# A change to a kernel

A Trainium2 kernel in raw Bass. Each change is traced through the code before it is run; then its result is given, and at the end why.

## The inputs

From the reference program:

~~~python
kernel_name = 'mk_gnn_preln_d4_gnn_r32_650ca6'
~~~

The reference program's inputs, by name, type and shape:

~~~text
x: float32 [3125, 128]
src: int32 [100000]
dst: int32 [100000]
L0_gnn_W1: float32 [128, 256]
L0_gnn_b1: float32 [256]
L0_gnn_W2: float32 [256, 128]
L0_gnn_b2: float32 [128]
L0_gnn_eps: float32 []
L1_gnn_W1: float32 [128, 128]
L1_gnn_b1: float32 [128]
L1_gnn_W2: float32 [128, 128]
L1_gnn_b2: float32 [128]
L2_gnn_W1: float32 [4, 128, 128]
L2_gnn_b1: float32 [4, 128]
L2_gnn_W2: float32 [4, 128, 128]
L2_gnn_b2: float32 [4, 128]
L2_gnn_gamma: float32 [4, 128]
L2_gnn_beta: float32 [4, 128]
L3_gnn_l1_w: float32 [3, 128, 128]
L3_gnn_l1_b: float32 [3, 128]
L3_gnn_bn_gamma: float32 [384]
L3_gnn_bn_beta: float32 [384]
L3_gnn_l2_w: float32 [3, 384, 128]
L3_gnn_l2_b: float32 [3, 128]
L3_gnn_fp_w: float32 [384, 128]
L3_gnn_fp_b: float32 [128]
~~~

## The kernel

This version passes the check below. Parts that the changes do not touch are left out, as marked.

~~~python
from contextlib import ExitStack
import concourse.bass as bass
from concourse import mybir
F32 = mybir.dt.float32
BF16 = mybir.dt.bfloat16
F16 = mybir.dt.float16
I32 = mybir.dt.int32
ALU = mybir.AluOpType
ACT = mybir.ActivationFunctionType
AX = mybir.AxisListType
P = 128
CH = 128
GC = 2
# ... lines 14 to 17 left out
GW = 20
EPS = 1e-5
PAD_SRC = -10000000
class Line:
# ... lines 22 to 26 left out
    def sync(self):
        self.eng.wait_ge(self.sem, self.off + self.n)
    def loop(self, times, per):
        start, off = self.n, self.off
        with self.eng.Fori(0, times) as i:
            self.off = off + i * per
            yield i
            assert self.n - start == per, (self.n - start, per)
        self.off, self.n = off, start + times * per
def divisor(n, most):
    return max(d for d in range(1, most + 1) if n % d == 0)
def build(nc, a, out):
# ... lines 39 to 41 left out
    PN = divisor(N, P)
    NT = N // PN
    assert NT % 4 == 1 and NT % 5 == 0
    NB = NT // 5
    BT = 5
    HT = (NT - 1) // 2
# ... lines 48 to 50 left out
    QG = divisor(G, P)
    KR = G // QG
    NCH = G * GC
    STEPS = G // (2 * HG)
    NTP = NT + NT % 2
    REST = WIN - 1
    KWP = NTP + REST * NT
    assert REST * NT <= 512 and KWP % 2 == 0 and NT * WIN < 2048
    AW = N + WIN
# ... lines 60 to 63 left out
    HC = HG * GC
    assert (2 * HC) % RING == 0 and HC >= RING + HG and HC % 2 == 0 and NCH % 2 == 0
    LAYERS = a["L2_gnn_W1"].shape[0]
    FW = P + 2
    X0 = P
# ... lines 69 to 74 stand in the diff
        def sb(name, shape, dt):
            return ctx.enter_context(nc.sbuf_tensor(name, shape, dt))
        def sem(name):
            return ctx.enter_context(nc.semaphore(name))
        def dram(name, shape, dt):
# ... lines 80 to 86 left out
        ADJ = sb("ADJ", [P, NT, AW], BF16)
        HPb = sb("HPb", [P, max(NT * 2 * FW, RING * OHW + 2 * HC * P + NT * GW, 8 * RW, 60 * P)], BF16)[:, :]
        XRf = sb("XRf", [P, max(NT * P, RW + SRW + KWP // 2 + 8 + P // 2 + GW * NT // 2 + FTW)], F32)[:, :]
        Zf = sb("Zf", [P, max(NT * P, 3 * NCH + (NCH + HC) // 2, 25 * P)], F32)[:, :]
        HP = HPb[:, 0:NT * 2 * FW].bitcast(F16).rearrange("p (t q f) -> p t q f", t=NT, q=2)
        XR = XRf[:, 0:NT * P].rearrange("p (t f) -> p t f", t=NT)
        Zn = Zf[:, 0:NT * P].rearrange("p (t f) -> p t f", t=NT)
        WB = sb("WB", [P, max(4 * P + 6 * NT, 3 * P + 18 * NT)], F32)
        STATS = WB[:, 3 * P:3 * P + 18 * NT].rearrange("p (q t c) -> p q t c", q=3, c=6)
        LNS = WB[:, 4 * P:4 * P + 6 * NT].rearrange("p (t c) -> p t c", c=6)
        BB = sb("BB", [P, P], F32)
        IDF = sb("IDF", [P, P], F32)
        IDB = sb("IDB", [P, P], BF16)
# ... lines 100 to 107 stand in the diff
        B_L0 = sb("B_L0", [P, 2], F32)
        B_L1 = sb("B_L1", [P, 1], F32)
        B_L2 = sb("B_L2", [P, 4, LAYERS], F32)
        B_L3 = sb("B_L3", [P, 4, 3], F32)
        Q_B1, Q_B2, Q_GA, Q_BE = range(4)
        R_B1, R_GA, R_BE, R_B2 = range(4)
        LOT = sb("LOT", [P, P], BF16)
        LOX = sb("LOX", [P, P], BF16)
        ROW = sb("ROW", [1, P], F32)
        PS = ctx.enter_context(nc.psum_tensor("PS", [P, 8, 512], F32))
# ... lines 118 to 124 left out
        DIL = small(NT)
# ... lines 126 to 128 left out
        RS = small(NT)
# ... lines 130 to 136 left out
        CF = small(1)
        BND = small(3)
        BNM = small(2)
# ... lines 140 to 147 left out
        HPf = HPb.bitcast(F32)
# ... lines 149 to 160 left out
        OHK = [HPb[:, k * OHW:k * OHW + KWP] for k in range(RING)]
        c0 = RING * OHW
        OHP = [HPb[:, c0 + k * HC * P:c0 + (k + 1) * HC * P].rearrange("p (n c) -> p n c", c=HC) for k in range(2)]
        OHG = [HPb[:, c0 + k * P:c0 + (k + 1) * P] for k in range(2)]
        c0 += 2 * HC * P
# ... lines 166 to 171 stand in the diff
        lo_d = dram("lo_d", [P, NT, AW], BF16)
        y_d = dram("y_d", [3, P, N], F32)
        q1_d = dram("q1_d", [NT, PN, P], F32)
        AG = [PS[:, 0, :], PS[:, 1, :]]
        TP, P1, P2, P3 = (PS[:, b, :] for b in (2, 3, 4, 5))
# ... lines 177 to 190 left out
        s_goh, s_gox, s_gline, s_glo = (sem("s_g" + n) for n in ("oh", "ox", "line", "lo"))
        s_lol, s_lox, s_lom, s_lod, s_loc = (sem("s_lo" + n) for n in "lxmdc")
# ... lines 193 to 195 left out
        ev = {p: {n: sem(f"{p}_{n}") for n in ("agg red hi hp " + more).split()}
              for p, more in PHASES.items()}
        s_ln = [[sem(f"ln{k}_{m}") for m in range(5)] for k in range(4)]
        s_soft, s_sc = sem("s_soft"), [sem(f"s_sc{m}") for m in range(6)]
        s_bn = {n: sem("bn_" + n) for n in ("var", "sd", "ab", "rel", "tr", "w")}
        s_wt, s_ones = sem("s_wt"), sem("s_ones")
        s_at = {n: sem("at_" + n) for n in ("tr", "act", "dve")}
# ... lines 203 to 442 left out
        def quick_build(role, e):
# ... lines 444 to 526 left out
            if role == "act":
# ... lines 528 to 534 left out
                with e.Fori(0, STEPS) as i:
                    for m in range(2 * HG):
# ... lines 537 to 542 left out
                        to = ADJ[0:PN, :, bass.ds(vals[g] + 1, REST)]
# ... lines 544 to 547 left out
        def general_build(role, e):
            KV = GW * NT
            ACC = PS[:, 0, 0:KV]
            if role == "dve":
# ... lines 552 to 562 left out
                for w in line.loop(GWN, 3):
# ... lines 564 to 573 left out
                    acc = ACC[0:PN].rearrange("p (d t) -> p t d", t=NT)
                    hi = ADJ[0:PN, :, bass.ds(w * GW, GW)]
# ... lines 576 to 579 left out
            if role == "pe":
                def product(w, c, k, first, last):
                    e.wait_ge(s_goh, (w * NCH + c + 1) * 2 + 2)
                    e.matmul(ACC, OHG[k], OHK[k][:, 0:KV], start=first, stop=last,
                             skip_group_check=True).then_inc(s_gox, 1)
# ... lines 585 to 598 left out
        def remainders(e):
            def bring(tiles0, count, turned):
                with e.Fori(0, count) as l:
                    with e.Fori(0, NT) as j:
                        with e.Fori(0, NT) as t:
                            e.wait_ge(s_lom, (tiles0 + l * NT + j) * NT + t + 1)
                            src = lo_d[0:PN, bass.ds(j, 1), bass.ds(t * PN, P)] if turned else \
                                lo_d[0:PN, bass.ds(t, 1), bass.ds(j * PN, P)]
                            e.dma_start(LOT[0:PN, :], src.rearrange("p o d -> p (o d)")).then_inc(s_lol, 16)
            e.wait_ge(s_glo, 16 * (GWN + 1))
            bring(0, 3 + LAYERS, False)
            e.wait_ge(s_lom, (3 + LAYERS) * NT * NT + 1)
            with e.Fori(0, NT) as t:
                with e.Fori(0, NT) as b:
                    m = t * NT + b
                    blk = lo_d[0:PN, bass.ds(t, 1), bass.ds(b * PN, PN)].rearrange("p o d -> p (o d)")
                    e.dma_start(LOX[0:PN, 0:PN], blk).then_inc(s_lod, 16)
                    e.wait_ge(s_loc, m + 1)
                    e.sem_inc(s_null, 1)
                    e.dma_start(blk, LOT[0:PN, 0:PN]).then_inc(s_lod, 16)
                    e.wait_ge(s_lod, (m + 1) * 32)
            bring((3 + LAYERS) * NT, 4, True)
        def layers(role, e, general):
# ... lines 622 to 629 left out
            lo_at = [0]
            if dve:
# ... lines 632 to 635 left out
                e.tensor_tensor(diag, diag, ones, ALU.add).then_inc(s_adj, 1)
                last = ADJ[0:PN, NT - 1, (NT - 1) * PN:NT * PN]
                e.tensor_tensor(last, last, IDB[0:PN, 0:PN], ALU.add).then_inc(s_adj, 1)
            def stats_of(j):
                return e.bn_stats(LNS[0:PN, bass.ds(j, 1), :].rearrange("p o c -> p (o c)"), tile_of(XR, j))
# ... lines 641 to 654 stand in the diff
                me, ve, mo, vo = (LNS[0:PN, :, c] for c in (1, 2, 4, 5))
                mean, var = MV[0:PN, :, 0], MV[0:PN, :, 1]
                line(e.tensor_tensor(mean, me, mo, ALU.add))
                line(e.tensor_tensor(TMP[0:PN], me, mo, ALU.subtract))
                line(e.tensor_tensor(var, ve, vo, ALU.add))
# ... lines 660 to 679 left out
                for b in range(NB + 1):
                    if b < NB:
                        for m in range(MINE):
                            j = b * BT + m
                            line(e.tensor_scalar(Zn[0:PN, j, :], XR[0:PN, j, :], RS[0:PN, j:j + 1],
                                                 NBI[0:PN, j:j + 1], ALU.mult, ALU.add))
                        line.sync()
# ... lines 687 to 693 stand in the diff
                e.wait_ge(stats, 1)
                e.activation(SDV[0:PN], MV[0:PN, :, 1], ACT.Sqrt, bias=EPSC[0:PN]).then_inc(sd, 1)
            def normalize_rest(k, ph):
                stats, sd, z, rs, za = s_ln[k]
                e.wait_ge(rs, 1)
                for b in range(NB):
                    for m in range(MINE, BT):
                        j = b * BT + m
                        e.activation(Zn[0:PN, j, :], XR[0:PN, j, :], ACT.Relu, bias=NBI[0:PN, j:j + 1],
# ... lines 703 to 724 stand in the diff
                line.sync()
                line(e.tensor_tensor(TMP[0:PN], v, hi, ALU.subtract))
                line.sync()
                line(e.tensor_scalar(lo, TMP[0:PN], LOW, None, ALU.mult))
                line.sync()
            def tiles(ph, base, post, per=None):
                if per:
                    loop = line.loop(HT, 2 * per)
                    for i in loop:
                        for k in range(2):
                            post(i * 2 + k, k, base + i * 2 + k + 1)
                else:
                    with e.Fori(0, HT) as i:
# ... lines 738 to 768 stand in the diff
                            lhs = ADJ[0:PN, t, bass.ds(j * PN, P)]
                        mm = e.matmul(AG[k][:, 0:2 * width], lhs, HP[0:PN, t, :, 0:width], start=(t == 0),
                                      stop=(t == NT - 1), skip_group_check=general)
                    if general:
                        with e.Fori(0, NT) as t:
                            m = (lo0 + base + j) * NT + t
                            e.wait_ge(s_lol, (m + 1) * 16)
                            mm = e.matmul(AG[k][:, 0:2 * width], LOT[0:PN, :],
                                          HP[0:PN, bass.ds(t, 1), :, 0:width].rearrange("p o q f -> p (o q) f"),
                                          start=False, stop=True, skip_group_check=True)
                            mm.then_inc(s_lom, 1)
                        e.wait_ge(s_lom, (lo0 + base + j + 1) * NT + 1)
                        e.sem_inc(E_["agg"], 1)
                    else:
# ... lines 783 to 792 stand in the diff
                    stages(NT - 1, 0, base + NT, q)
            def tile_of(X, j):
                return X[0:PN, bass.ds(j, 1), :].rearrange("p o f -> p (o f)")
            def parts_sum(E_, k, n, to, width=P, scale=None, factor=1.0, plus=None):
                done(E_["agg"], n)
                step, width = width, min(width, to.shape[1])
                to = to[:, 0:width]
                hi, lo = AG[k][0:PN, 0:width], AG[k][0:PN, step:step + width]
# ... lines 801 to 815 left out
            def z_of(j):
                return Zf[0:PN, bass.ds(j * P, P)]
            s0w, s1w = ST[0:PN, 0, :], ST[0:PN, 1, :]
            s0, s1 = s0w[:, 0:P], s1w[:, 0:P]
            E0 = ev["L0"]
# ... lines 821 to 827 stand in the diff
                line(e.memset(HP[0:PN, :, 0, X0], 1.0))
                line(e.memset(HP[0:PN, :, 1, X0], 0.0))
                line.sync()
                e.sem_inc(s_ones, 1)
# ... lines 832 to 836 left out
            if dve:
                def post(j, k, n):
                    line(e.tensor_scalar(s1, z_of(j), EPSL[0:PN], None, ALU.mult))
                    line.sync()
                    done(E0["tr"], n - 1)
                    done(E0["agg"], n)
                    line(e.tensor_copy(DEG[0:PN, bass.ds(j, 1)], AG[k][0:PN, X0:X0 + 1]))
                    parts_sum(E0, k, n, s0, X0 + 1, plus=s1).then_inc(E0["red"], 1)
                def late(j, k, n):
                    done(E0["d2"], n)
                    done(E0["red"], n if isinstance(j, int) else n + 1)
                    line(e.tensor_tensor(s1, P2[0:PN, 0:P], BB[0:PN, :], ALU.add))
                    line.sync()
                    line(e.tensor_scalar(z_of(j), s1, 0.0, None, ALU.max))
                    line.sync()
                    e.tensor_reduce(MX[0:PN, bass.ds(j, 1)], z_of(j), AX.X, ALU.max, negate=True)\
                     .then_inc(E0["z"], 1)
                    line(e.tensor_tensor(tile_of(XR, j), tile_of(XR, j), z_of(j), ALU.add))
                    line.sync()
                    line(stats_of(j))
                paired(0, post, late, 3, 4)
                line.sync()
            if act:
                e.wait_ge(s_w, 16 * N_CONST)
                def post(j, k, n):
                    done(E0["tr"], n)
                    e.copy(SF[:, 0, 0:PN], TP[:, 0:PN]).then_inc(E0["cf"], 1)
                    done(E0["d1"], n)
                    done(E0["d2"], n - 1)
                    for m in range(2):
                        e.activation(SG[:, m, 0:PN], P1[:, m * P:m * P + PN], ACT.Relu, bias=B_L0[:, m:m + 1])\
                         .then_inc(E0["rg"], 1)
                def late(j, k, n):
                    done(E0["z"], n)
                    e.wait_ge(E0["ex"], n)
                    settle()
                    e.activation(SF[0:PN, 1, :], z_of(j), ACT.Exp, bias=MX[0:PN, bass.ds(j, 1)],
                                 accum_out=SE[0:PN, bass.ds(j, 1)]).then_inc(E0["ex"], 1)
                paired(0, post, late)
            if pe:
                def stages(j, k, n, q):
# ... lines 878 to 880 left out
                    if q == 1:
                        done(E0["cf"], n)
                        for m in range(2):
                            mm = e.matmul(P1[:, m * P:m * P + PN], WB[:, m * P:(m + 1) * P], SF[:, 0, 0:PN],
                                          start=True, stop=True)
                        mm.then_inc(E0["d1"], 1)
                    if q == 2:
                        done(E0["rg"], n * 2)
                        done(E0["z"], n - 1)
                        for m in range(2):
                            mm = e.matmul(P2[0:PN, 0:P], SG[:, m, 0:PN], WB[:, (2 + m) * P:(3 + m) * P],
                                          start=(m == 0), stop=(m == 1))
                        mm.then_inc(E0["d2"], 1)
                def first():
# ... lines 895 to 924 left out
            if dve:
                def post(j, k, n):
                    done(E1["tr"], n - 1)
                    parts_sum(E1, k, n, s0, P, (di(j), di(j))).then_inc(E1["red"], 1)
                def late(j, k, n):
                    done(E1["d2"], n)
                    e.tensor_scalar(z_of(j), P2[0:PN, 0:P], di(j), None, ALU.mult).then_inc(E1["z"], 1)
                paired(0, post, late, 1, 0)
            if act:
                def post(j, k, n):
                    done(E1["tr"], n)
                    e.copy(SF[:, 0, 0:PN], TP[:, 0:PN]).then_inc(E1["cf"], 1)
                    done(E1["d1"], n)
                    done(E1["d2"], n - 1)
                    e.activation(SG[:, 0, 0:PN], P1[:, 0:PN], ACT.Relu, bias=B_L1[:, :]).then_inc(E1["rg"], 1)
                tiles("L1a", 0, post)
            if pe:
                def stages(j, k, n, q):
# ... lines 943 to 949 left out
                    if q == 2:
                        done(E1["rg"], n)
                        done(E1["z"], n - 1)
                        e.matmul(P2[0:PN, 0:P], SG[:, 0, 0:PN], WL1[:, 1], start=True, stop=True)\
                         .then_inc(E1["d2"], 1)
                aggregate("L1a", 0, P, False, 0, stages, lambda: e.wait_ge(s_sc[4], 1))
# ... lines 956 to 958 left out
            if dve:
                def post(j, k, n):
                    parts_sum(E1b, k, n, s1, P, (di(j), di(j))).then_inc(E1b["red"], 1)
                    done(E1b["red"], n)
                    xj = tile_of(XR, j)
                    line(e.tensor_tensor(s0, s1, INV[0:PN], ALU.mult))
                    line(e.tensor_tensor(xj, xj, WL1[0:PN, 2], ALU.add))
                    line.sync()
                    line(e.tensor_tensor(xj, xj, s0, ALU.add))
                    line.sync()
                    line(stats_of(j))
# ... lines 970 to 974 left out
            E2 = ev["L2"]
            layer_norm(2, "L2")
            if sp:
                done(E0["d2"], NT)
                with e.Fori(0, LAYERS) as l:
                    done(s_bn["w"], l)
                    e.dma_start(WB[:, 0:P], a["L2_gnn_W1"][bass.ds(l, 1)].rearrange("o p n -> (o p) n"))\
                     .then_inc(s_wt, 16)
                    e.dma_start(WB[:, P:2 * P], a["L2_gnn_W2"][bass.ds(l, 1)].rearrange("o p n -> (o p) n"))\
                     .then_inc(s_wt, 16)
            def bias2(q, l):
                return B_L2[:, q, bass.ds(l, 1)]
            def zc_of(j):
                return Zf[:, bass.ds(j * PN, PN)]
            def turned_block(b):
                return RB[b % 2][0:PN, 0:BT * P].rearrange("p (t f) -> p t f", f=P)
            if dve:
# ... lines 992 to 994 left out
                line(e.scalar_tensor_tensor(out=SDV[:, 0:LAYERS], in0=SDV[:, 0:LAYERS], scalar=N ** 0.5,
                                            in1=RS[:, 0:LAYERS], op0=ALU.mult, op1=ALU.add))
                line.sync()
                line(e.tensor_scalar(SDV[:, 0:LAYERS], SDV[:, 0:LAYERS], 1 / TOP, 1e-30, ALU.mult, ALU.max))
# ... lines 999 to 1024 stand in the diff
                    line(e.reciprocal(BNR, BNS))
                    line.sync()
                    line(e.tensor_tensor(BNA[:, 0:1], BNR, bias2(Q_GA, l), ALU.mult))
                    line.sync()
# ... lines 1029 to 1039 left out
                    for b in range(NB):
                        n = (l + 1) * NB + b + 1
                        if last:
                            e.wait_ge(s_bn["tr"], n - NB)
                            xb = XR[0:PN, b * BT:(b + 1) * BT, :]
                            line(e.tensor_tensor(xb, xb, turned_block(b), ALU.add))
                            line.sync()
                            e.sem_inc(E2["hp"], 1)
# ... lines 1048 to 1066 stand in the diff
                    def relu(b):
                        zb = Zf[:, b * BT * PN:(b + 1) * BT * PN]
                        e.activation(zb, zb, ACT.Relu, bias=BNB[:, 0:1], scale=BNA[:, 0:1]).then_inc(s_bn["rel"], 1)
                    relu(0)
                    for b in range(NB):
                        if b + 1 < NB:
# ... lines 1073 to 1096 stand in the diff
                        if b >= 2:
                            done(E2["hp"], (l + 1) * NB + b - 1)
                        for m in range(BT):
                            c = (b * BT + m) * PN
# ... lines 1101 to 1173 stand in the diff
            Q1T = [HPf[:, (27 + k) * P:(28 + k) * P] for k in range(2)]
            L2R = Zf[:, 0:9 * P].rearrange("p (j g n) -> p j g n", j=3, g=3)
            L2T = Zf[:, 9 * P:18 * P].rearrange("p (j g n) -> p j g n", j=3, g=3)
            BBR, FP, FB = Zf[:, 18 * P:21 * P], Zf[:, 21 * P:24 * P], Zf[:, 24 * P:25 * P]
            VZ, CZ = Zf[:, 0:9 * P], BBR
            VA, BR, CA = Zf[:, 9 * P:15 * P], Zf[:, 15 * P:18 * P], Zf[:, 21 * P:23 * P]
# ... lines 1180 to 1186 stand in the diff
                e.dma_start(BB[0:1, :], a["L3_gnn_l1_b"][1:2]).then_inc(s_wt, 16)
                def post(j, k, n):
                    e.wait_ge(E3["z"], n * 2 + 1)
                    e.dma_start(y_d[1][:, bass.ds(j * PN, PN)], SG[:, 0, 0:PN]).then_inc(s_y, 16)
                    e.dma_start(y_d[0][:, bass.ds(j * PN, PN)], SG[:, 1, 0:PN]).then_inc(s_y, 16)
                tiles("L3a", 0, post)
                e.wait_ge(E3["d1"], NT + 1)
                e.dma_start(BB[0:1, :], a["L3_gnn_l1_b"][2:3]).then_inc(s_wt, 16)
# ... lines 1195 to 1201 left out
                def post(j, k, n):
                    e.wait_ge(E3b["z"], n + 1)
                    e.dma_start(y_d[2][:, bass.ds(j * PN, PN)], SG[:, 0, 0:PN]).then_inc(s_y, 16)
                tiles("L3b", 0, post)
            wt0 = 32 * LAYERS
            def mix_dve(E_, first):
                yb = 0 if first else 32 * NT
                def early(j, k, n):
# ... lines 1210 to 1215 left out
                    e.sem_inc(E_["red"], 1)
# ... lines 1217 to 1221 left out
                def late(j, k, n):
# ... lines 1223 to 1232 left out
                    for r, src, bias, q in outs:
                        e.bn_stats(STATS[:, q, bass.ds(j, 1), :].rearrange("p o c -> p (o c)"), SG[:, r, 0:PN])\
                         .then_inc(E_["z"], 1)
                return early, late, 5 if first else 2, 2 if first else 1
            def mix_act(E_, first):
                def post(j, k, n):
                    done(E_["tr"], n)
                    done(E_["d1"], n - 1)
                    e.copy(SF[:, 0, 0:PN], TP[:, 0:PN]).then_inc(E_["cf"], 1)
                    if first:
                        e.copy(SF[:, 1, 0:PN], TP[:, P:P + PN]).then_inc(E_["cf"], 1)
                    e.copy(ROW[0:1, 0:PN], TP[0:1, 2 * P:2 * P + PN]).then_inc(E_["cf"], 1)
                return post
            def mix_pe(E_, first, wq):
                per = 3 if first else 2
                def stages(j, k, n, q):
                    if q == 0:
# ... lines 1250 to 1253 left out
                        e.matmul(TP[0:1, 2 * P:2 * P + PN], s0w[:, X0:X0 + 1], IDF[0:PN, 0:PN], start=True, stop=True)\
                         .then_inc(E_["tr"], 1)
                    if q == 2:
# ... lines 1257 to 1259 left out
                        mm = e.matmul(P1[:, 0:PN], BB[0:1, :], ROW[0:1, 0:PN], start=False, stop=True)
                        if first:
                            mm = e.matmul(P1[:, P:P + PN], WB[:, 0:P], SF[:, 1, 0:PN], start=True, stop=True)
                        mm.then_inc(E_["d1"], 1)
                return stages
# ... lines 1265 to 1280 stand in the diff
            split("L3b", lambda: done(E3["z"], 2 * NT))
            if dve:
                line(e.tensor_copy(MX[0:PN], TMP[0:PN]))
                line.sync()
                extra_column(MX[0:PN])
# ... lines 1286 to 1289 left out
            if pe:
                def first():
                    e.wait_ge(s_rt, 2)
                    e.wait_ge(s_wt, wt0 + 48)
                def turn_weights():
                    e.wait_ge(s_vw, 80)
                    for j in range(3):
                        for g in range(3):
                            mm = e.transpose(PS[:, 4 + j, g * P:(g + 1) * P], L2R[:, j, g, :], IDF[:, :])
                        mm.then_inc(s_vt, 1)
# ... lines 1300 to 1309 left out
            if act:
                for j in range(3):
                    e.wait_ge(s_vt, j + 1)
                    line(e.copy(L2T[:, j].rearrange("p g n -> p (g n)"), PS[:, 4 + j, 0:3 * P]))
                    line(e.activation(BBR[:, j * P:(j + 1) * P], IDF[:, :], ACT.Identity,
                                      bias=B_L3[:, R_B2, j:j + 1], scale=0.0))
                    line.sync()
                    e.sem_inc(s_vc, 1)
                for j in range(3):
                    e.wait_ge(s_vm, j + 1)
                    bank = (7, 4, 5)[j]
                    e.copy(VZ.rearrange("p (g j n) -> p g j n", g=3, j=3)[:, :, j, :],
                           PS[:, bank, 0:3 * P].rearrange("p (g n) -> p g n", g=3)).then_inc(s_vv, 1)
                    e.copy(CZ[:, j * P:(j + 1) * P], PS[:, bank, 3 * P:4 * P]).then_inc(s_vv, 1)
            if dve:
# ... lines 1325 to 1366 left out
                scale = CA[:, 0:P].rearrange("p (o n) -> p o n", o=1).broadcast_to([P, 2, P])
# ... lines 1368 to 1408 left out
                def post(j, k, n):
                    e.wait_ge(s_yl[k], (j - k) * 4 + 16)
                    for q in range(3):
                        yt = YT[k][:, q, 0:PN]
                        ins = e.activation(yt, yt, ACT.Relu, bias=BNB[:, q:q + 1], scale=BNA[:, q:q + 1])
                        ins.then_inc(s_vr, 1)
# ... lines 1415 to 1423 left out
                def post(j, k, n):
                    e.wait_ge(s_vr, n * 3 + 1)
                    e.wait_ge(s_vd, n)
                    for q in range(3):
                        mm = e.matmul((P1, P2)[k % 2][0:PN, 0:3 * P], YT[k][:, q, 0:PN], VW[:, q * 3 * P:(q + 1) * 3 * P],
                                      start=(q == 0), stop=(q == 2))
                    mm.then_inc(s_vq, 1)
# ... lines 1431 to 1453 left out
                def post(j, k, n):
                    done(Ec["z"], n - 1)
                    e.dma_start(SG[0:PN, 0, :], q1_d[bass.ds(j, 1)].rearrange("o p f -> (o p) f"))\
                     .then_inc(s_q1l, 16)
                tiles("L3c", 0, post)
                def post(j, k, n):
                    done(Ed["z"], n)
                    e.dma_start(out[bass.ds(j * PN, PN)], s1).then_inc(s_out, 16)
# ... lines 1462 to 1464 left out
                def post(j, k, n):
                    line(parts_sum(Ec, k, n, s1))
                    line.sync()
                    e.sem_inc(Ec["red"], 1)
                    e.wait_ge(s_q1l, n * 16 + 1)
                    line(e.scalar_tensor_tensor(out=s0, in0=s1, scalar=di(j), in1=SG[0:PN, 0, :], op0=ALU.mult,
                                                op1=ALU.add))
                    line.sync()
                    line(e.tensor_scalar(z_of(j), s0, di(j), LOW, ALU.mult, ALU.mult))
                    line.sync()
                    e.sem_inc(Ec["z"], 1)
# ... lines 1476 to 1481 left out
                def post(j, k, n):
                    line(parts_sum(Ed, k, n, s0))
                    line.sync()
                    e.sem_inc(Ed["red"], 1)
                    e.wait_ge(s_out, (n - 1) * 16 + 1)
                    line(e.scalar_tensor_tensor(out=s1, in0=s0, scalar=di(j), in1=INV[0:PN], op0=ALU.mult,
                                                op1=ALU.mult))
                    line.sync()
                    line(e.tensor_tensor(s1, s1, tile_of(XR, j), ALU.add))
                    line.sync()
                    e.sem_inc(Ed["z"], 1)
# ... lines 1493 to 1533 left out
~~~

## The check

Each version is built for the chip and then run in the instruction-level simulator with its race detector on. The run must end, and the outputs must be finite and agree with the reference within bounds. A version can fail by a data race, a semaphore race, a deadlock, NaN or inf, wrong values, a read of memory that it has not written, or a refusal by the build. The simulator fills memory that was never written with NaN and refuses most reads of bytes that still belong to an earlier tile.

## Change 1, to the kernel above

~~~diff
--- before.py
+++ after.py
@@ -69,6 +69,15 @@
     LOW = 2048.0
     TOP = 16384.0
     SPREAD = 32.0
+    SPANS, j0 = [], 0
+    while j0 < NT:
+        left = NT - j0
+        n = 4 if left > 5 else (left + 1) // 2 if left > 2 else left
+        SPANS.append((j0, n))
+        j0 += n
+    NC = len(SPANS)
+    TURN = ((0, 8, "act"), (8, 8, "dve"), (16, 8, "act"), (24, 1, "dve"))
+    assert NT == 25
     assert (E + N) * P ** 0.5 / SPREAD < 60000
     ctx = ExitStack()
     with ctx:
@@ -100,8 +109,9 @@
         WL1 = sb("WL1", [P, 3, P], F32)
         INV = sb("INV", [P, P], F32)
         ST = sb("ST", [P, 2, FW], F32)
-        SF = sb("SF", [P, 2, P], F32)
-        SG = sb("SG", [P, 2, P], F32)
+        SFG = sb("SFG", [P, 4, P], F32)
+        SF, SG = SFG[:, 0:2, :], SFG[:, 2:4, :]
+        HID = SFG[:, :, :].rearrange("p q n -> p (q n)")[:, 0:4 * PN]
         SMW = 12 * NT + 24
         SM = sb("SM", [P, SMW], F32)
         FL = sb("FL", [P, 4], I32)
@@ -166,6 +176,7 @@
         LOB = HPb[:, c0:c0 + NT * GW].rearrange("p (t d) -> p t d", t=NT)
         KT, PT, KGT = (Zf[:, k * NCH:(k + 1) * NCH] for k in range(3))
         PTH = Zf[:, 3 * NCH:3 * NCH + (NCH + HC) // 2].bitcast(F16)
+        GAT = HPf[:, NT * FW:NT * FW + 4 * PN]
         XIN = HPf[:, 0:NT * P].rearrange("p (t f) -> p t f", t=NT)
         IOC = XRf[:, RW:RW + HC * P // 2].bitcast(F16).rearrange("p (n c) -> p n c", c=HC)
         base_d = dram("base_d", [G + 1], I32)
@@ -641,14 +652,17 @@
             def block(b):
                 t = slice(b * BT, (b + 1) * BT) if isinstance(b, int) else bass.ds(b * BT, BT)
                 return Zn[0:PN, t, :], HP[0:PN, t, 0, 0:P], HP[0:PN, t, 1, 0:P]
-            def high_part(E_, b, z=None):
+            ONE_SUM = ("L2",)
+            def high_part(ph, b, z=None):
                 zb, hi, lo = block(b)
-                e.activation(hi, zb if z is None else z, ACT.Copy, scale=1 / LOW).then_inc(E_["hi"], 1)
-            def low_part(E_, b, n, z=None):
-                done(E_["hi"], n)
+                e.activation(hi, zb if z is None else z, ACT.Copy, scale=1.0 if ph in ONE_SUM else 1 / LOW)\
+                 .then_inc(ev[ph]["hi"], 1)
+            def low_part(ph, b, n, z=None):
+                done(ev[ph]["hi"], n)
                 zb, hi, lo = block(b)
-                e.scalar_tensor_tensor(out=lo, in0=hi, scalar=-LOW, in1=zb if z is None else z,
-                                       op0=ALU.mult, op1=ALU.add).then_inc(E_["hp"], 1)
+                e.scalar_tensor_tensor(out=lo, in0=hi, scalar=-1.0 if ph in ONE_SUM else -LOW,
+                                       in1=zb if z is None else z, op0=ALU.mult, op1=ALU.add)\
+                 .then_inc(ev[ph]["hp"], 1)
             MINE = 3
             def normalize(k, weight=None, ph=None):
                 stats, sd, z, rs, za = s_ln[k]
@@ -687,7 +701,7 @@
                         zb = Zn[0:PN, b * BT:b * BT + MINE, :]
                         e.tensor_scalar(zb, zb, 0.0, None, ALU.max).then_inc(z, 1)
                     if b and ph:
-                        low_part(ev[ph], b - 1, b)
+                        low_part(ph, b - 1, b)
                 e.wait_ge(z, NB)
             def deviation(k):
                 stats, sd, z, rs, za = s_ln[k]
@@ -703,22 +717,25 @@
                                      scale=RS[0:PN, j:j + 1]).then_inc(za, 1)
                     e.wait_ge(za, (b + 1) * (BT - MINE))
                     e.wait_ge(z, b + 1)
-                    high_part(ev[ph], b)
-            def layer_norm(k, ph, weight=None):
+                    high_part(ph, b)
+            def layer_norm(k, ph, weight=None, between=None):
                 if dve:
                     normalize(k, weight, ph)
                 if act:
                     deviation(k)
+                if between and (act or dve):
+                    between()
+                if act:
                     normalize_rest(k, ph)
             def split(ph, wait_z):
                 if act:
                     wait_z()
                     for b in range(NB):
-                        high_part(ev[ph], b)
+                        high_part(ph, b)
                 if dve:
                     wait_z()
                     for b in range(NB):
-                        low_part(ev[ph], b, b + 1)
+                        low_part(ph, b, b + 1)
             def extra_column(v):
                 hi, lo = HP[0:PN, :, 0, X0], HP[0:PN, :, 1, X0]
                 line(e.tensor_copy(hi, v))
@@ -738,31 +755,50 @@
                         for k in range(2):
                             post(i * 2 + k, k, base + i * 2 + k + 1)
                 post(NT - 1, 0, base + NT)
-            def paired(base, early, late, per_early=0, per_late=0):
+            def paired(base, early, late, per_early=0, per_late=0, row=None):
                 def turns(i):
                     for k in range(2):
                         j = i * 2 + k
                         early(j + 1, 1 - k, base + j + 2)
                         late(j, k, base + j + 1)
+                        if row and (not isinstance(j, int) or j + 4 < NT):
+                            row(j + 4)
+                if row:
+                    row(2)
                 early(0, 0, base + 1)
-                if per_early or per_late:
+                if row:
+                    row(3)
+                    for i in line.loop(HT - 2, 2 * (per_early + per_late)):
+                        turns(i)
+                    turns(HT - 2)
+                    turns(HT - 1)
+                elif per_early or per_late:
                     for i in line.loop(HT, 2 * (per_early + per_late)):
                         turns(i)
                 else:
                     with e.Fori(0, HT) as i:
                         turns(i)
                 late(NT - 1, 0, base + NT)
-            def aggregate(ph, base, width, turned, hp_base, stages, first_wait, q0=9, q1=14, closing=None):
+            def aggregate(ph, base, width, turned, hp_base, stages, first_wait, q0=9, q1=14, closing=None, turning=None):
                 E_ = ev[ph]
                 spots = {NT * q0 // 20: 0, NT * q1 // 20: 1, NT - 1: 2}
                 lo0 = lo_at[0]
                 def one(j, k, n, late, first=False):
                     done(E_["red"], n - 2 if not first else base)
+                    row = None
+                    if turning and (not isinstance(j, int) or j + 2 < NT):
+                        row = j + 2
+                    if turning:
+                        e.wait_ge(s_at["act"], j * 2 + 2)
+                        e.wait_ge(s_at["dve"], j * 2 + 2)
                     for t in range(NT):
                         if first and t % BT == 0:
                             done(E_["hp"], hp_base + t // BT + 1)
                         if late is not None and t in spots:
                             stages(*late, spots[t])
+                        if row is not None and t in (2, 10):
+                            turning(row, t // 5)
+                            turning(row, t // 5 + 1)
                         if turned:
                             lhs = ADJ[0:PN, bass.ds(j, 1), t * PN:t * PN + P].rearrange("p o d -> p (o d)")
                         else:
@@ -783,10 +819,17 @@
                         mm.then_inc(E_["agg"], 1)
                 first_wait()
                 one(0, 0, base + 1, None, True)
-                with e.Fori(0, (NT - 1) // 4) as i:
-                    for k in range(4):
-                        j = i * 4 + k
+                def turns(i, per):
+                    for k in range(per):
+                        j = i * per + k
                         one(j + 1, (k + 1) % 2, base + j + 2, (j, k % 2, base + j + 1))
+                if turning:
+                    with e.Fori(0, HT - 1) as i:
+                        turns(i, 2)
+                    turns(HT - 1, 2)
+                else:
+                    with e.Fori(0, (NT - 1) // 4) as i:
+                        turns(i, 4)
                 if closing:
                     closing()
                 for q in range(3):
@@ -821,7 +864,7 @@
             if dve:
                 e.wait_ge(s_w, 16 * N_CONST)
                 line(e.tensor_scalar(EPSL, EPS0, 1 / LOW, None, ALU.mult))
-                line(e.memset(CF, 1.0))
+                line(e.memset(CF, 1 / LOW))
                 e.wait_ge(s_xg if general else s_x, 16)
                 line(e.tensor_copy(XR[0:PN], XIN[0:PN]))
                 line.sync()
@@ -999,26 +1042,26 @@
                 line.sync()
                 line(e.reciprocal(RS[:, 0:LAYERS], SDV[:, 0:LAYERS]))
                 line.sync()
-                line(e.tensor_scalar(RS[:, 0:LAYERS], RS[:, 0:LAYERS], LOW, None, ALU.mult))
-                line.sync()
+            def span(v, c):
+                j0, n = SPANS[c]
+                return v[:, j0 * PN:(j0 + n) * PN]
+            def first_of(v, c):
+                return v[:, 0:SPANS[c][1] * PN]
             def layer2(l, last):
-                base = l * NT
+                base = l * NC
                 if dve:
                     done(E2["hp"], (l + 1) * NB)
                     settle()
-                    def post(j, k, n):
-                        done(E2["tr"], n - 1)
-                        parts_sum(E2, k, n, s0).then_inc(E2["red"], 1)
-                    def late(j, k, n):
+                    for c in range(NC):
+                        n = base + c + 1
                         done(E2["d2"], n)
-                        e.tensor_scalar(zc_of(j), P2[:, 0:PN], bias2(Q_B2, l), None, ALU.add)\
+                        e.tensor_scalar(span(Zf, c), first_of(P2, c), bias2(Q_B2, l), None, ALU.add)\
                          .then_inc(E2["z"], 1)
                         done(E2["z"], n)
-                        line(e.bn_stats(STATS[:, 0, bass.ds(j, 1), :].rearrange("p o c -> p (o c)"), zc_of(j)))
-                        line.sync()
-                    paired(base, post, late, 1, 1)
+                        line(e.bn_stats(STATS[:, 0, c, :], span(Zf, c)))
+                    line.sync()
                     settle()
-                    line(e.bn_aggr(BNM, STATS[:, 0, :, :].rearrange("p t c -> p (t c)")))
+                    line(e.bn_aggr(BNM, STATS[:, 0, 0:NC, :].rearrange("p t c -> p (t c)")))
                     line.sync()
                     e.sem_inc(s_bn["var"], 1)
                     e.wait_ge(s_bn["sd"], l + 1)
@@ -1048,19 +1091,21 @@
                             for m in range(BT):
                                 line(stats_of(b * BT + m))
                         else:
-                            low_part(E2, b, n, turned_block(b))
+                            low_part("L2", b, n, turned_block(b))
                     if last:
                         line.sync()
                 if act:
-                    def post(j, k, n):
-                        done(E2["tr"], n)
-                        e.activation(SF[:, 0, 0:PN], TP[:, 0:PN], ACT.Copy, scale=CF).then_inc(E2["cf"], 1)
+                    for c in range(NC):
+                        n = base + c + 1
+                        done(E2["agg"], n)
+                        done(E2["d1"], n - 1)
+                        e.activation(first_of(GAT, c), first_of(AG[c % 2], c), ACT.Copy, scale=CF)\
+                         .then_inc(E2["red"], 1)
                         done(E2["d1"], n)
                         done(E2["d2"], n - 1)
                         settle()
-                        e.activation(SG[:, 0, 0:PN], P1[:, 0:PN], ACT.Relu, bias=bias2(Q_B1, l))\
+                        e.activation(first_of(HID, c), first_of(P1, c), ACT.Relu, bias=bias2(Q_B1, l))\
                          .then_inc(E2["rg"], 1)
-                    tiles("L2", base, post)
                     e.wait_ge(s_bn["var"], l + 1)
                     e.activation(BNS, BNM[:, 1:2], ACT.Sqrt, bias=EPSC).then_inc(s_bn["sd"], 1)
                     e.wait_ge(s_bn["ab"], l + 1)
@@ -1073,24 +1118,51 @@
                             relu(b + 1)
                         if not last:
                             e.wait_ge(s_bn["tr"], l * NB + b + 1)
-                            high_part(E2, b, turned_block(b))
+                            high_part("L2", b, turned_block(b))
                 if pe:
-                    def stages(j, k, n, q):
-                        if q == 0:
-                            done(E2["red"], n)
-                            e.transpose(TP[:, 0:PN], s0, IDF[0:PN, 0:PN]).then_inc(E2["tr"], 1)
-                        if q == 1:
-                            done(E2["cf"], n)
-                            e.matmul(P1[:, 0:PN], WB[:, 0:P], SF[:, 0, 0:PN], start=True, stop=True)\
-                             .then_inc(E2["d1"], 1)
-                        if q == 2:
-                            done(E2["rg"], n)
-                            done(E2["z"], n - 1)
-                            e.matmul(P2[:, 0:PN], WB[:, P:2 * P], SG[:, 0, 0:PN], start=True, stop=True)\
-                             .then_inc(E2["d2"], 1)
-                    aggregate("L2", base, P, False, l * NB, stages,
-                              lambda: e.wait_ge(s_wt, (l + 1) * 32))
-                    e.wait_ge(E2["d2"], (l + 1) * NT + 1)
+                    def hidden(c):
+                        done(E2["red"], base + c + 1)
+                        e.matmul(first_of(P1, c), WB[:, 0:P], first_of(GAT, c), start=True, stop=True)\
+                         .then_inc(E2["d1"], 1)
+                    def outputs(c):
+                        done(E2["rg"], base + c + 1)
+                        done(E2["z"], base + c)
+                        e.matmul(first_of(P2, c), WB[:, P:2 * P], first_of(HID, c), start=True, stop=True)\
+                         .then_inc(E2["d2"], 1)
+                    e.wait_ge(s_wt, (l + 1) * 32)
+                    for c, (j0, nt) in enumerate(SPANS):
+                        acc = first_of(AG[c % 2], c)
+                        if c >= 2:
+                            done(E2["red"], base + c - 1)
+                        for t in range(NT):
+                            if c == 0 and t % BT == 0:
+                                done(E2["hp"], l * NB + t // BT + 1)
+                            if c and t == 5:
+                                hidden(c - 1)
+                            if c and t == 11:
+                                outputs(c - 1)
+                            for q in range(2):
+                                mm = e.matmul(acc, HP[0:PN, t, q, 0:P], ADJ[0:PN, t, j0 * PN:(j0 + nt) * PN],
+                                              start=(t + q == 0), stop=(t == NT - 1 and q == 1),
+                                              skip_group_check=general)
+                        if general:
+                            lo0 = lo_at[0] + l * NT
+                            for j in range(j0, j0 + nt):
+                                with e.Fori(0, NT) as t:
+                                    e.wait_ge(s_lol, ((lo0 + j) * NT + t + 1) * 16)
+                                    for q in range(2):
+                                        mm = e.matmul(acc[:, (j - j0) * PN:(j - j0 + 1) * PN],
+                                                      HP[0:PN, bass.ds(t, 1), q, 0:P].rearrange("p o f -> p (o f)"),
+                                                      LOT[0:PN, 0:PN], start=False, stop=(q == 1),
+                                                      skip_group_check=True)
+                                    mm.then_inc(s_lom, 1)
+                            e.wait_ge(s_lom, (lo0 + j0 + nt) * NT + 1)
+                            e.sem_inc(E2["agg"], 1)
+                        else:
+                            mm.then_inc(E2["agg"], 1)
+                    hidden(NC - 1)
+                    outputs(NC - 1)
+                    e.wait_ge(E2["d2"], (l + 1) * NC + 1)
                     e.sem_inc(s_bn["w"], 1)
                     for b in range(NB):
                         e.wait_ge(s_bn["rel"], l * NB + b + 1)
@@ -1101,73 +1173,55 @@
                             mm = e.transpose(RB[b % 2][0:PN, m * P:(m + 1) * P], Zf[:, c:c + PN], IDF[:, :])
                         mm.then_inc(s_bn["tr"], 1)
             if dve:
-                for l in line.loop(LAYERS - 1, 2 * NT + 8):
+                for l in line.loop(LAYERS - 1, NC + 8):
                     layer2(l, False)
             elif act or pe:
                 with e.Fori(0, LAYERS - 1) as l:
                     layer2(l, False)
             layer2(LAYERS - 1, True)
             lo_at[0] += NT * LAYERS
-            TB = [(q * NT // 4, (q + 1) * NT // 4) for q in range(4)]
-            banks = [PS[:, q, :].bitcast(BF16) for q in range(8)]
-            PB = P
+            bank0 = PS[:, 0, :].bitcast(BF16)
             if general and pe:
                 with e.Fori(0, NT * NT) as m:
                     e.wait_ge(s_lod, m * 32 + 16)
-                    e.transpose(banks[0][0:PN, 0:PN], LOX[0:PN, 0:PN], IDB[0:PN, 0:PN]).then_inc(s_lox, 1)
+                    e.transpose(bank0[0:PN, 0:PN], LOX[0:PN, 0:PN], IDB[0:PN, 0:PN]).then_inc(s_lox, 1)
             if general and dve:
                 with e.Fori(0, NT * NT) as m:
                     e.wait_ge(s_lox, m + 1)
-                    e.tensor_copy(LOT[0:PN, 0:PN], banks[0][0:PN, 0:PN]).then_inc(s_loc, 1)
+                    e.tensor_copy(LOT[0:PN, 0:PN], bank0[0:PN, 0:PN]).then_inc(s_loc, 1)
             if general and pe:
                 e.wait_ge(s_loc, NT * NT)
-            ALONE = min(4, (NT - 1) // 2 * 2)
-            def turn_row(t, k, wait):
-                for q, (b0, b1) in enumerate(TB):
-                    if wait == "first":
-                        e.wait_ge(s_at["act"], (t - 2) * 4 + q + 1)
-                    if wait == "shared":
-                        if q % 2:
-                            e.wait_ge(s_at["dve"], (t - 2 - ALONE) * 2 + q // 2 + 1)
-                        else:
-                            e.wait_ge(s_at["act"], ALONE * 4 + (t - 2 - ALONE) * 2 + q // 2 + 1)
-                    for b in range(b0, b1):
-                        mm = e.transpose(banks[k * 4 + q][0:PN, (b - b0) * PB:(b - b0) * PB + PN],
-                                         ADJ[0:PN, bass.ds(t, 1), b * PN:(b + 1) * PN]
-                                         .rearrange("p o d -> p (o d)"), IDB[0:PN, 0:PN])
-                    mm.then_inc(s_at["tr"], 1)
-            def copy_row(t, k, mine):
-                for q in mine:
-                    b0, b1 = TB[q]
-                    e.wait_ge(s_at["tr"], t * 4 + q + 1)
-                    to = ADJ[0:PN, bass.ds(t, 1), b0 * PN:b1 * PN].rearrange("p o (b d) -> p (o b) d", d=PN)
-                    fr = banks[k * 4 + q][0:PN, 0:(b1 - b0) * PB].rearrange("p (b d) -> p b d", d=PB)[:, :, 0:PN]
-                    (e.tensor_copy if dve else e.copy)(to, fr).then_inc(s_at["dve" if dve else "act"], 1)
-            def rows(t0, t1, do):
-                if t1 > t0:
-                    with e.Fori(t0 // 2, t1 // 2) as i:
-                        for k in range(2):
-                            do(i * 2 + k, k)
+            def turned_in(part):
+                b0, n, _ = TURN[part]
+                q = 4 + 2 * (part % 2)
+                if n < 4:
+                    return PS[0:PN, q, 0:n * PN]
+                return PS[0:PN, q:q + n // 4, 0:4 * PN]
+            def turn_part(r, part, first=False):
+                b0, n, who = TURN[part]
+                if not first:
+                    e.wait_ge(s_at[who], r * 2 + part // 2)
+                for m in range(n):
+                    b = b0 + m
+                    mm = e.matmul(PS[:, 4 + 2 * (part % 2) + m // 4, m % 4 * PN:(m % 4 + 1) * PN],
+                                  ADJ[0:PN, bass.ds(r, 1), b * PN:b * PN + P].rearrange("p o d -> p (o d)"),
+                                  IDB[0:PN, 0:PN], start=True, stop=True)
+                mm.then_inc(s_at["tr"], 1)
+            def copy_row(r):
+                for part in ((1, 3) if dve else (0, 2)):
+                    b0, n, who = TURN[part]
+                    e.wait_ge(s_at["tr"], r * 4 + part + 1)
+                    to = ADJ[0:PN, bass.ds(r, 1), b0 * PN:(b0 + n) * PN].rearrange("p o d -> p (o d)")
+                    if n > 4:
+                        to = to.rearrange("p (q d) -> p q d", d=4 * PN)
+                    (e.tensor_copy if dve else e.copy)(to, turned_in(part)).then_inc(s_at[who], 1)
             if pe:
-                turn_row(0, 0, None)
                 done(E2["hp"], (LAYERS + 1) * NB)
-                turn_row(1, 1, None)
-                mid = min(ALONE + 2, NT - 1)
-                rows(2, mid, lambda t, k: turn_row(t, k, "first"))
-                rows(mid, NT - 1, lambda t, k: turn_row(t, k, "shared"))
-                turn_row(NT - 1, 0, "shared" if NT - 1 >= ALONE + 2 else "first")
-            if dve:
-                normalize(3, DIL[0:PN])
-                rows(ALONE, NT - 1, lambda t, k: copy_row(t, k, (1, 3)))
-                copy_row(NT - 1, 0, (1, 3))
-                for b in range(NB):
-                    low_part(ev["L3a"], b, b + 1)
-            if act:
-                deviation(3)
-                rows(0, ALONE, lambda t, k: copy_row(t, k, range(4)))
-                rows(ALONE, NT - 1, lambda t, k: copy_row(t, k, (0, 2)))
-                copy_row(NT - 1, 0, (0, 2))
-                normalize_rest(3, "L3a")
+                turn_part(0, 0, True)
+                turn_part(0, 1, True)
+                for r, part in ((0, 2), (0, 3), (1, 0), (1, 1), (1, 2), (1, 3)):
+                    turn_part(r, part)
+            layer_norm(3, "L3a", DIL[0:PN], (lambda: (copy_row(0), copy_row(1))))
             VW = HPf[:, 0:9 * P]
             CB = HPf[:, 12 * P:15 * P]
             YT = [HPf[:, (15 + 3 * k) * P:(18 + 3 * k) * P].rearrange("p (q n) -> p q n", q=3) for k in range(4)]
@@ -1180,7 +1234,7 @@
             Y = lambda q: y_d[q]
             E3, E3b = ev["L3a"], ev["L3b"]
             if sp:
-                done(E2["d2"], NT * LAYERS)
+                done(E2["d2"], NC * LAYERS)
                 e.dma_start(WB[:, 0:3 * P].rearrange("p (q n) -> p q n", q=3),
                             a["L3_gnn_l1_w"].rearrange("q p n -> p q n")).then_inc(s_wt, 16)
                 e.wait_ge(s_ln[3][0], 1)
@@ -1265,16 +1319,22 @@
             if dve:
                 extra_column(DI[0:PN])
                 e.sem_inc(s_rt, 1)
-                paired(0, *mix_dve(E3, True))
+                paired(0, *mix_dve(E3, True), copy_row)
             if act:
-                tiles("L3a", 0, mix_act(E3, True))
+                post = mix_act(E3, True)
+                copy_row(2)
+                with e.Fori(0, HT - 1) as i:
+                    for k in range(2):
+                        copy_row(i * 2 + k + 3)
+                        post(i * 2 + k, k, i * 2 + k + 1)
+                for j in range(2 * (HT - 1), NT):
+                    post(j, j % 2, j + 1)
             if pe:
                 def first():
-                    e.wait_ge(s_at["act"], 2 * NT + 2 * ALONE)
-                    e.wait_ge(s_at["dve"], 2 * (NT - ALONE))
                     e.wait_ge(s_rt, 1)
                     e.wait_ge(s_wt, wt0 + 32)
-                aggregate("L3a", 0, X0 + 1, True, 0, mix_pe(E3, True, 1), first, 12, 16)
+                aggregate("L3a", 0, X0 + 1, True, 0, mix_pe(E3, True, 1), first, 12, 16,
+                          turning=turn_part)
             lo_at[0] += NT
             if dve:
                 done(E3["z"], 2 * NT)
~~~

### Trace

1. Hunks in diff order.
 - SPANS, NC and TURN are added, with an assert that NT is 25.
 - SF and SG become halves of SFG; HID views the first 4*PN words of SFG.
 - GAT is a view of HPf behind HP.
 - high_part and low_part take a phase name; L2 drops LOW from its split.
 - normalize calls low_part by phase name.
 - layer_norm gains `between`; split is adapted.
 - paired gains `row`; aggregate gains `turning` and waits on s_at.
 - CF is set to 1/LOW, and the BN scale loses its LOW factor.
 - layer2 works on spans: banks 0, 1, 3, 4 and E2 semaphores agg, red, d1, rg, d2, z.
 - The row turning of ADJ moves to matmuls into banks 4-7, with s_at tr/act/dve; rows 0 and 1 are turned before L3a and the rest inside it.
 - sp waits for NC*LAYERS on d2.
 - L3a's act, dve and pe loops carry the rows.

2. Spans. With NT=25, `left` runs 25, 21, 17, 13, 9, 5, 2, and n is 4,4,4,4,4,3,2, so NC=7 and the sum is 25. With PN at most 128, 4*PN is at most 512 fp32, one bank. TURN covers 8+8+8+1 = 25 blocks.

3. Do the new views fit? HID is 4*PN words of the 512 in SFG. GAT starts at word NT*FW = 3250 and ends at most at 3762. HPb is at least 60*P = 7680 bf16, which is 3840 words. GAT lies behind HP and inside the buffer.

4. Is the scale in L2 still consistent? `EPSL = EPS0/LOW` and `z_of(j) = s0*di*LOW` indicate that z carries a factor LOW. The old hi was z/LOW. For the first layer hi is now z itself, so the aggregate is LOW times the true sum and `memset(CF, 1 / LOW)` undoes it. Later layers lose LOW from RS, so hi keeps its old value there. The lines computing later CF values are left out. The printed ones agree.

5. layer2 handshakes. `done(x, n)` pairs with explicit waits such as `e.wait_ge(E2["d2"], (l + 1) * NC + 1)`, so these semaphores appear to start one up and done means n real completions.
 - Bank reuse: PE starts span c>=2 after `done(E2["red"], base + c - 1)`, the read of span c-2.
 - GAT: act waits for d1 of n-1 before overwriting it.
 - HID: act waits for d2 of n-1.
 - P1: hidden(c) waits for red of c. Act raises it after the relu of c-1, and the Trainium skill states that ScalarE's queue is strict FIFO.
 - P2: outputs(c) waits for z of c-1.
 Span 0, span 3 and span 6 all follow this; the tail calls hidden(6) and outputs(6). The dve line count is NC bn_stats plus the 8, matching the removal of one line in post and one in late per tile. The d2 total for sp is 7*LAYERS.

6. Are the L2 operands legal? Stationary is HP [PN, P], moving is ADJ [PN, n*PN], output is [P, n*PN] fp32 in PSUM. The contraction is over source partitions, so the result is already feature-major and the removed transpose is not needed. bf16 against fp16 operands existed before with the roles swapped.

7. Turning matmul. `ADJ[..., b*PN : b*PN+P]` as stationary against IDB gives the block's transpose in rows 0:PN; extra rows are not copied. Part 0 reads into the start of block 8, which part 1's copy overwrites. That copy waits for tr >= r*4+2, after part 0's matmuls, and the Trainium skill says matmuls complete in program order. No race follows. Parts 0 and 2 share banks 4-5, parts 1 and 3 share 6-7, each guarded by `e.wait_ge(s_at[who], r * 2 + part // 2)`. The first use of those banks follows `done(E2["hp"], (LAYERS + 1) * NB)`, after RB has been read.

8. Who supplies those counts before L3a? PE's order is (0,0), (0,1), (0,2), (0,3), (1,0), (1,1), (1,2), (1,3).
 - (0,0) and (0,1) do not wait; tr reaches 2.
 - (0,2) waits for act >= 1, given by act's copy of (0,0); tr reaches 3.
 - (0,3) has who "dve" and waits for dve >= 0*2 + 3//2 = 1, which needs dve's copy of (0,1).
 s_at has no initial count: the removed code's final wait `2 * NT + 2 * ALONE` equals exactly the number of act copies.

9. When does dve make that copy? `layer_norm(3, "L3a", DIL[0:PN], (lambda: (copy_row(0), copy_row(1))))` on dve runs `normalize(k, weight, ph)` in full and only then `between()`. With ph = "L3a", normalize at b=1 runs `low_part(ph, b - 1, b)`, whose first line is `done(ev[ph]["hi"], n)` with n=1. So dve needs act's first high_part of L3a before it can leave normalize. The removed code called `normalize(3, DIL[0:PN])` without a phase, copied its rows, and only afterwards ran low_part.

10. Can act give that hi? On act, layer_norm runs deviation, then `between()`, then normalize_rest, which holds the only `high_part(ph, b)` for this phase. In between, copy_row(0) waits for tr >= 1 and tr >= 3, both met. copy_row(1) waits for tr >= 1*4+0+1 = 5. tr stands at 3, because PE is held in (0,3).

11. Does anything break the circle? PE (0,3) waits for dve's copy of (0,1); dve waits for hi; act raises hi only after copy_row(1); copy_row(1) waits for tr=5, which needs PE past (0,3). Each engine runs its stream in order, and, a start count of one on hi aside, the other streams raise neither hi of L3a nor s_at. Were s_at to start at 1, (1,1) would still wait for dve >= 2, act's part 2 of row 1 would need tr >= 7, and the same circle would remain. Were done off by one, b=2 would block in the same way. The circle holds on every schedule.

12. Remaining places. In aggregate, one(0) turns row 2 at t=2 and t=10, one(22) turns row 24, and one(23) and one(24) turn none. Act's copies run 2, then 3 to 24. dve's run 2, 3, then j+4 up to 24. Those counts agree, but this stage is not reached.

13. Forecast. Steps 2 to 7 close. Steps 8 to 11 give a cycle among PE, act and dve before L3a that no schedule avoids, so the version should hang there, ahead of any output comparison.

Verdict before the run: it deadlocks (chance of passing: 4 in 100).

### Result

The version deadlocked.

~~~text
DeadlockException: Deadlock detected!
simulate(): machine quiescent with 56 timeline(s) still parked — deadlock:
  core 0 I-1598: parked on SemWait { wait: SyncWait { sync_type: semaphore, id: 231, ant_name: Some("at_tr"), wait_mode: sem_ge_imm, wait_value: Some(5), wait_reg: None }, receive_overhead_ns: 8 }
  core 0 I-20780: parked on SemWait { wait: SyncWait { sync_type: semaphore, id: 172, ant_name: Some("L3a_hi"), wait_mode: sem_ge_imm, wait_value: Some(2), wait_reg: None }, receive_overhead_ns: 7 }
[cut]
~~~

## Trying a fix

Steps 8 to 11 found this: at_tr 5 is act's copy_row(1), and L3a_hi 2 is dve's first low_part inside normalize, done adding one. The list is cut. Dve must copy both rows before any low_part; layer_norm chooses that order.

~~~diff
--- before.py
+++ after.py
@@ -721,5 +721,5 @@
             def layer_norm(k, ph, weight=None, between=None):
                 if dve:
-                    normalize(k, weight, ph)
+                    normalize(k, weight, None if between else ph)
                 if act:
                     deviation(k)
@@ -728,4 +728,7 @@
                 if act:
                     normalize_rest(k, ph)
+                if between and dve:
+                    for b in range(NB):
+                        low_part(ph, b, b + 1)
             def split(ph, wait_z):
                 if act:
~~~

Dve now leaves normalize needing only act's deviation, copies rows 0 and 1, and so frees PE's (0,3). Act then passes copy_row(1) and raises hi for the NB low_part calls, whose total is unchanged. Layer norms without between keep their order. The row counts inside L3a agree on paper; the left-out mix lines, which share banks with the turning, and the new L2 scales remain the risk. Chance of passing: 82 in 100.

The patched version passed the check.

The pass confirms that the circle is gone and that the L2 and turning hunks work together in the simulator; no hunk ran alone, and the patched version was not run on a chip. The patch cures the fault, giving up `low_part` inside `normalize` for L3a.

"Dve must copy both rows" is too strong: `copy_row(0)` on dve gives dve >= 2, enough for tr 7, the highest count that act's `copy_row(1)` waits for. That the left-out mix lines share banks with the turning is a guess: the printed mix lines use banks 2 and 3, and `AG` is banks 0 and 1.

## Why change 1 failed

The rule comes from the code: each engine's program meets its waits in order, so a wait must not precede, on its own engine, an increment that its supplier needs first, directly or through another engine. Before the change the L3a `low_part` calls stood behind all of dve's row copies, so none of those copies waited behind hi. A chip would hang too; the Trainium skill lists an unsatisfiable set of semaphore waits as a cause of hangs.

The trace in hindsight. The trace's verdict was right, and steps 8 to 11 decided it.

Step 4 rests on left-out lines: of its two signs of a factor LOW in z, `EPSL` belongs to L0 and `z_of(j) = s0*di*LOW` to the last part of L3, and neither is printed where L2 begins. Step 5 guesses at `done`; the message fits that guess. The patched version keeps the hunks behind steps 2 to 7 and 12, so its pass settles those doubts for the simulator, for the hunks taken together.

To carry over. When a change reorders waits or increments among several engines, list both in program order for each engine and look for a circle, including one through a third engine that feeds the others.
